# A change to a kernel

A Trainium2 kernel in raw Bass. Each change is traced through the code before it is run; then its result is given, and at the end why.

## The kernel

This version passes the check below. Parts that the changes do not touch are left out, as marked.

~~~python
from contextlib import ExitStack
import numpy as np
import concourse.bass as bass
from concourse import mybir
F32 = mybir.dt.float32
F32R = mybir.dt.float32r
I32 = mybir.dt.int32
ALU = mybir.AluOpType
ACT = mybir.ActivationFunctionType
TABLES = 26
FEATURES = TABLES + 1
SLOTS = 32
COLUMNS = 14
PAIR_PARTS = 4
HOT = (0, 2, 1, 7, 13, 16, 19, 21, 23, 25)
HOT_PARTS = (10, 10, 8, 8, 8, 8, 8, 8, 8, 8)
STEPS = ((0, 8, 2), (0, 0, 8), (1, 8, 2), (1, 0, 8)) + tuple((n, 0, 8) for n in range(2, len(HOT)))
STEP_PARTS = 8
GATHERED = tuple(i for i in range(TABLES) if i not in HOT)
UNIT, BLOCK = 32, 64
TOGETHER = 4
GROUPS = len(GATHERED) // TOGETHER
UNITS_PER_TILE = 4
GATHERS = UNITS_PER_TILE * GROUPS
RING = 4
TURN_EARLY = {5 + u: u for u in range(7)}
EARLY = len(TURN_EARLY)
WARM = (4, 4, 4, 2)
FEATURE_OF = (0, *(1 + i for i in HOT), *(1 + i for i in GATHERED))
# ... lines 30 to 42 left out
FREE_ROWS = ((27, 5, 0, 4), (59, 5, 0, 4), (91, 5, 0, 3), (123, 3, 0, 3), (64, 64, 3, 1))
def dense_places():
    return [(p, i) for row, rows, part, parts in FREE_ROWS for p in range(row, row + rows) for i in range(part, part + parts)]
def pieces():
    whole = [(n * BLOCK, BLOCK) for n in range(7)]
    return whole + [(7 * BLOCK, UNIT), (7 * BLOCK + UNIT, UNIT)]
PIECES = pieces()
def pieces_through(sample):
    return sum(first + count <= sample for first, count in PIECES)
def dlrm_program(nc, ids, gathered_tables, hot_ids, hot_tables, dense_t, w_pairs, w_again, w2, columns, last_rows, late_rows, y):
    dim, batch = dense_t.shape
    P = 128
    tiles, units, blocks = batch // P, batch // UNIT, batch // BLOCK
    tile_blocks, quads = P // BLOCK, BLOCK // 4
    hidden1, hidden2 = w_pairs.shape[2], w2.shape[1]
    n1, n2 = hidden1 // P, hidden2 // P
    n_hot = len(HOT)
    table_ring, ids_ring, unit_ring = 6, 6, 8
    n_steps = len(STEPS)
    hot_list = [(n, c) for n, (of, first, count) in enumerate(STEPS) for c in range(count)]
    act_share = [i for i, (n, c) in enumerate(hot_list) if c == 5]
    assert GROUPS == 4 and len(GATHERED) % TOGETHER == 0 and hidden1 == 512 and 1 + n_hot + len(GATHERED) == FEATURES
    with ExitStack() as ctx:
        def sbuf(name, shape, dt=F32):
            return ctx.enter_context(nc.sbuf_tensor(name, shape, dt))
        def psum(name, shape):
            return ctx.enter_context(nc.psum_tensor(name, shape, F32))
        def sem(name):
            return ctx.enter_context(nc.semaphore(name))
        ids_sb = sbuf("ids_sb", [P, tiles + 1, GATHERS], I32)
        row_at = sbuf("row_at", [P, tiles, GATHERS], I32)
        rows = sbuf("rows", [P, unit_ring, GROUPS, dim])
        whole_t = sbuf("whole_t", [P, 1 + n_hot, batch])
        features_t = sbuf("features_t", [P, RING * BLOCK, SLOTS])
        pairs = sbuf("pairs", [P, 2, 2, PAIR_PARTS, P])
        late_sb = sbuf("late_sb", [P, PAIR_PARTS], I32)
        w_pairs_sb = sbuf("w_pairs_sb", [P, PAIR_PARTS, hidden1])
        w_again_sb = sbuf("w_again_sb", [P, PAIR_PARTS, hidden1])
        w2_sb = sbuf("w2_sb", [P, n1, hidden2])
        b1_sb = sbuf("b1_sb", [P, n1])
        last_rows_sb = sbuf("last_rows_sb", [P, 2, hidden2])
        hidden1_t = sbuf("hidden1_t", [P, n1, P])
        biased2 = sbuf("biased2", [P, 2, hidden2])
        weighed2 = sbuf("weighed2", [P, 2, hidden2])
        y_columns = sbuf("y_columns", [P, tiles])
        y_rows = sbuf("y_rows", [tiles, P])
        ident = sbuf("ident", [P, P])
        row_ids = sbuf("row_ids", [P, 2, max(HOT_PARTS)])
# ... lines 91 to 98 left out
        layer1_ps = psum("layer1_ps", [P, 512])
        layer2_ps = psum("layer2_ps", [P, 512])
        ids_in, dense_in, rows_found = sem("ids_in"), sem("dense_in"), sem("rows_found")
        hot_ids_in = [sem(f"hot_ids_in{n}") for n in range(n_hot)]
        hot_in = [sem(f"hot_in{n}") for n in range(n_steps)]
        weights_in, pair_weights_in = sem("weights_in"), sem("pair_weights_in")
        w_summed, start_zeroed = sem("w_summed"), sem("start_zeroed")
        w_banked = sem("w_banked")
        ident_zeroed, ident_made, row_ids_made = sem("ident_zeroed"), sem("ident_made"), sem("row_ids_made")
        hi_made, hi_banked, lo_made, distance_made = sem("hi_made"), sem("hi_banked"), sem("lo_made"), sem("distance_made")
        one_hot_dve, one_hot_act = sem("one_hot_dve"), sem("one_hot_act")
        step_used, whole_made = sem("step_used"), sem("whole_made")
        dense_joined = [sem(f"dense_joined{t}") for t in range(tiles)]
        rows_in = [sem(f"rows_in{u}") for u in range(units)]
        first_ids_in = sem("first_ids_in")
        last_rows_in = sem("last_rows_in")
        turned, placed = sem("turned"), sem("placed")
        whole_placed, first_placed = sem("whole_placed"), sem("first_placed")
        gram_done, pairs_act, pairs_dve, folded = sem("gram_done"), sem("pairs_act"), sem("pairs_dve"), sem("folded")
        layer1_done, layer1_out = sem("layer1_done"), sem("layer1_out")
        layer2_done, layer2_biased = sem("layer2_done"), sem("layer2_biased")
        y_out, y_turned, y_copied, y_stored = sem("y_out"), sem("y_turned"), sem("y_copied"), sem("y_stored")
        n_pair_loads, n_other_loads = 2, 4
        slots = features_t[:, :, :].rearrange("p b s -> p s b")
        first_gathered = 1 + n_hot
        def ring_at(n):
            return n % RING * BLOCK
        flat_features = features_t[:, :, :].rearrange("p b s -> p (b s)")
        def turned_at(u):
            return turn_ps[:, u % 2, :]
        def unit_columns(u):
            at = ring_at(u // 2) + u % 2 * UNIT
            return features_t[:, at:at + UNIT, first_gathered:FEATURES]
        def turned_unit(u):
            return turned_at(u).rearrange("p (b s) -> p b s", s=TOGETHER * GROUPS)
        last_turned = turned_at(units)[:, 0:UNIT * TOGETHER].rearrange("p (b s) -> p b s", s=TOGETHER)
        def pair_block(n, j, k):
            count = len(range(k, COLUMNS, 4))
            first, size = PIECES[n]
            b, nq = first % P + j, size // 4
            at = 2 * COLUMNS * (j % 2)
            src = gram_ps[32 * j:32 * j + FEATURES, n % 2, 0:nq, at:at + 2 * COLUMNS].rearrange("p q (h c) -> p q h c", h=2)
            src = src[:, :, :, k:k + 4 * (count - 1) + 1:4].rearrange("p q h i -> p h i q")
            return pairs[32 * k:32 * k + FEATURES, first // P % 2, :, 0:count, b:b + 4 * (nq - 1) + 1:4], src
        def quadrants_of_act(n):
            return (0,) if n == 7 else (0, 1)
        def hot_bank(n):
            return gram_ps[:, (n + n_hot) % 2, 0:quads // 2, :].rearrange("p q c -> p (q c)")
        banks = [layer1_ps[:, :], layer2_ps[:, :], gram_ps[:, 0, quads // 2:, :].rearrange("p q c -> p (q c)")]
        weight_banks = [layer1_ps[:, :], layer2_ps[:, :]]
        banked = [(n, c, min(count - c, 4)) for n, (of, first, count) in enumerate(STEPS) for c in range(0, count, 4)]
        def banked_before(n):
            return len([at for at in banked if at[0] < n])
        def columns_of(c, count):
            return slice(c * dim, (c + count) * dim)
        def row_id(n, c):
            of, first, count = STEPS[n]
            return row_ids[:, int(HOT_PARTS[of] != STEP_PARTS), first + c:first + c + 1]
        def last_of_table(n):
            return n + 1 == n_steps or STEPS[n + 1][0] != STEPS[n][0]
        def one_hot_at(i):
            n, c = hot_list[i]
            return one_hot[:, n % 2, c, :]
        def parts_made(n, of_act):
            return len([i for i, (m, c) in enumerate(hot_list) if m < n and (i in act_share) == of_act])
        layer1_at = [layer1_ps[:, m * P:(m + 1) * P] for m in range(n1)]
        layer2_at = [layer2_ps[:, h * hidden2:(h + 1) * hidden2] for h in range(2)]
        spare = gram_ps[:, 1, quads // 2:quads // 2 + 2, :].rearrange("p q c -> p (q c)")
        last_layer1_at = [layer1_ps[:, 0:P], turn_ps[:, 0, 0:P], turn_ps[:, 1, 0:P], spare]
        y_rows_at = layer1_ps[0:tiles, P:2 * P]
        def table_of(n):
            of, first, count = STEPS[n]
            at = (sum(HOT_PARTS[:of]) + first) * dim
            return hot_tables[:, at:at + count * dim]
        with nc.Block() as block:
            @block.sync
            def _(sp):
                sp.dma_start(ids_sb[:, 0:2, :], ids[:, 0:2, :]).then_inc(first_ids_in, 16)
                for n, (of, first, count) in enumerate(STEPS):
                    if n == 2:
                        sp.wait_ge(hot_in[0], 16)
                    if of != STEPS[n - 1][0] or n == 0:
                        if of >= ids_ring:
                            sp.wait_ge(one_hot_dve, parts_made(n - ids_ring + 1, False))
                            sp.wait_ge(one_hot_act, parts_made(n - ids_ring + 1, True))
                        sp.dma_start(hot_ids_sb[:, of % ids_ring, :], hot_ids[of:of + 1, :].broadcast_to([P, batch])).then_inc(hot_ids_in[of], 16)
                    if n >= table_ring:
                        sp.wait_ge(lo_made, banked_before(n - table_ring + 1))
                    if n >= 2:
                        sp.dma_start(table_sb[:, n % table_ring, 0:count * dim], table_of(n)).then_inc(hot_in[n], 16)
                    if n == 3:
                        sp.dma_start(ids_sb[:, 2:, :], ids[:, 2:, :]).then_inc(ids_in, 16)
                sp.dma_start(whole_t[:, 0, :], dense_t).then_inc(dense_in, 16)
                sp.dma_start(w_pairs_sb[:, :, :], w_pairs).then_inc(pair_weights_in, 16)
                sp.dma_start(w_again_sb[:, :, :], w_again).then_inc(pair_weights_in, 16)
                sp.dma_start(w2_sb[:, :, :], w2.rearrange("(c p) n -> p c n", p=P)).then_inc(weights_in, 16)
                sp.dma_start(last_rows_sb[:, :, :], last_rows.broadcast_to([P, 2, hidden2])).then_inc(weights_in, 16)
                def join_dense(t):
                    at = 0
                    for row, rows, part, parts in FREE_ROWS:
                        sp.dma_start(pairs[row:row + rows, t % 2, 0, part:part + parts, :],
                                     dense_t[at:at + rows * parts, t * P:(t + 1) * P].rearrange("(r i) b -> r i b", i=parts)
                                     ).then_inc(dense_joined[t], 16)
                        at += rows * parts
                sp.wait_ge(start_zeroed, 3)
                join_dense(0)
                join_dense(1)
                for t in range(tiles - 2):
                    sp.wait_ge(layer1_done, (t + 1) * n1)
                    join_dense(t + 2)
                sp.wait_ge(y_copied, 1)
                sp.dma_start(y.rearrange("(t p) o -> t (p o)", p=P), y_rows[:, :]).then_inc(y_stored, 16)
                sp.wait_ge(y_stored, 16)
            @block.gpsimd
            def _(pool):
                nc.gpsimd.memset(ident[:, :], 0.0).then_inc(ident_zeroed, 1)
                for kind, parts in enumerate((STEP_PARTS, max(HOT_PARTS))):
                    nc.gpsimd.iota(row_ids[:, kind, 0:parts], pattern=[[1, parts]], base=0, channel_multiplier=parts,
                                   allow_small_or_imprecise_dtypes=True).then_inc(row_ids_made, 1)
                pool.wait_ge(ident_zeroed, 1)
                nc.gpsimd.affine_select(out=ident[:, :], in_=ident[:, :], compare_op=ALU.not_equal, fill=1.0,
                                        base=0, pattern=[[-1, P]], channel_multiplier=1).then_inc(ident_made, 1)
                for t in range(tiles):
                    pool.wait_ge(rows_found, 1 + min(t, 1))
                    for h in range(UNITS_PER_TILE):
                        u = UNITS_PER_TILE * t + h
                        if unit_ring <= u < unit_ring + EARLY:
                            pool.wait_ge(step_used, [n for n, early in TURN_EARLY.items() if early == u - unit_ring][0] + 1)
                        elif u >= unit_ring + EARLY:
                            pool.wait_ge(turned, u - unit_ring - EARLY + 1)
                        for m in range(GROUPS):
                            at = h * GROUPS + m
                            pool.indirect_dma_start(rows[:, u % unit_ring, m, :], None, gathered_tables,
                                                    bass.IndirectOffsetOnAxis(ap=row_at[:, t, at:at + 1], axis=0)
                                                    ).then_inc(last_rows_in if t == tiles - 1 and at == GATHERS - 1
                                                               else rows_in[UNITS_PER_TILE * t + h], 16)
            @block.scalar
            def _(act):
                act.dma_start(table_sb[:, 0, 0:STEPS[0][2] * dim], table_of(0)).then_inc(hot_in[0], 16)
                act.dma_start(table_sb[:, 1, :], table_of(1)).then_inc(hot_in[1], 16)
                act.dma_start(b1_sb[:, :], columns).then_inc(weights_in, 16)
                act.dma_start(late_sb[:, :], late_rows).then_inc(weights_in, 16)
                def place_unit(u):
                    if u // 2 >= RING:
                        act.wait_ge(gram_done, u // 2 - RING + 1)
                    if u >= EARLY:
                        act.wait_ge(turned, u - EARLY + 1)
                    else:
                        act.wait_ge(step_used, [n for n, early in TURN_EARLY.items() if early == u][0] + 1)
                    act.copy(unit_columns(u), turned_unit(u)).then_inc(placed, 1)
                def place_last_unit():
                    u, most = units - 1, TOGETHER * (GROUPS - 1)
                    act.wait_ge(gram_done, u // 2 - RING + 1)
                    act.wait_ge(turned, u - EARLY + 1)
                    act.copy(unit_columns(u)[:, :, 0:most], turned_unit(u)[:, :, 0:most]).then_inc(placed, 1)
                    act.wait_ge(turned, u - EARLY + 2)
                    act.copy(unit_columns(u)[:, :, most:], last_turned).then_inc(placed, 1)
                def act_part(n):
                    at = [hot_list[i][0] for i in act_share].index(n)
                    return at, act_share[at]
                def distance_part(n):
                    of = STEPS[n][0]
                    at, i = act_part(n)
                    act.wait_ge(hot_ids_in[of], 16)
                    if at >= 2:
                        act.wait_ge(one_hot_act, at - 1)
                    nc.scalar.activation(distance[:, at % 2, :], hot_ids_sb[:, of % ids_ring, :], ACT.Abs, scale=-1.0,
                                         bias=row_id(*hot_list[i])).then_inc(distance_made, 1)
                def one_hot_part(n):
                    at, i = act_part(n)
                    if n >= 2:
                        act.wait_ge(step_used, n - 1)
                    act.wait_ge(distance_made, at + 1)
                    nc.scalar.activation(one_hot_at(i), distance[:, at % 2, :], ACT.Relu, scale=-1.0,
                                         bias=1.0).then_inc(one_hot_act, 1)
                def high_part(n):
                    act.wait_ge(hot_in[n], 16)
                    if n >= 3:
                        act.wait_ge(step_used, n - 2)
                    own = columns_of(0, STEPS[n][2])
                    nc.scalar.activation(table_hi[:, n % 3, own], table_sb[:, n % table_ring, own], ACT.Copy).then_inc(hi_made, 1)
                def bank_high(n):
                    for at, (step, c, count) in enumerate(banked):
                        if step == n:
                            if at >= 3:
                                act.wait_ge(lo_made, at - 2)
                            act.wait_ge(hi_made, n + 1)
                            nc.scalar.activation(banks[at % 3][:, 0:count * dim], table_hi[:, n % 3, columns_of(c, count)].bitcast(F32),
                                                 ACT.Copy).then_inc(hi_banked, 1)
                def copy_whole(n):
                    of = STEPS[n][0]
                    act.wait_ge(step_used, n + 1)
                    for first, end in ((0, BLOCK), (BLOCK, RING * BLOCK)) if of == n_hot - 1 else ((0, RING * BLOCK),):
                        act.copy(features_t[:, first:end, 1 + of], hot_bank(of)[:, first:end]).then_inc(first_placed, 1)
                    nc.scalar.activation(whole_t[:, 1 + of, RING * BLOCK:], hot_bank(of)[:, RING * BLOCK:], ACT.Copy).then_inc(whole_made, 1)
                def bank_weights(parts):
                    act.wait_ge(pair_weights_in, 16 * n_pair_loads)
                    for i in parts:
                        if i < 2:
                            act.wait_ge(lo_made, len(banked))
                        else:
                            act.wait_ge(w_summed, i - 1)
                        nc.scalar.activation(weight_banks[i % 2], w_again_sb[:, i, :], ACT.Copy).then_inc(w_banked, 1)
                high_part(0)
                bank_high(0)
                high_part(1)
# ... lines 305 to 312 left out
                for n in range(2, n_steps):
# ... lines 314 to 320 left out
                        distance_part(n + 1)
                    if n + 2 < n_steps:
                        bank_high(n + 2)
                    if n == n_steps - 1:
                        bank_weights((0, 1))
                    if n - 1 in TURN_EARLY:
                        place_unit(TURN_EARLY[n - 1])
                    if n == n_steps - 1:
                        bank_weights((2, 3))
                copy_whole(n_steps - 1)
                place_unit(TURN_EARLY[n_steps - 1])
                place_unit(7)
                def pairs_of_act(n, quadrants=(0, 1)):
                    act.wait_ge(gram_done, n + 1)
                    for j in quadrants:
                        for k in range(4):
                            last = act.copy(*pair_block(n, j, k))
                    if j == quadrants_of_act(n)[-1]:
                        last.then_inc(pairs_act, 1)
                def layer1_relu(t, at):
                    if t >= 1:
                        act.wait_ge(layer2_done, t)
                    for m in range(n1):
                        if t < tiles - 1:
                            act.wait_ge(layer1_done, (t + 1) * n1)
                        else:
                            act.wait_ge(layer1_done, t * n1 + m + 1)
                        nc.scalar.activation(hidden1_t[:, m, :], at[m], ACT.Relu, bias=b1_sb[:, m:m + 1]).then_inc(layer1_out, 1)
# ... lines 349 to 371 left out
                layer1_relu(tiles - 1, last_layer1_at)
                act.wait_ge(y_turned, 1)
                act.copy(y_rows[:, :], y_rows_at).then_inc(y_copied, 1)
            @block.vector
            def _(dve):
                nc.vector.memset(features_t[:, :, FEATURES:SLOTS], 0.0).then_inc(start_zeroed, 1)
                dve.wait_ge(first_ids_in, 16)
                nc.vector.tensor_tensor(row_at[:, 0, :], ids_sb[:, 1, :], ids_sb[:, 0, :], ALU.add).then_inc(rows_found, 1)
                dve.wait_ge(row_ids_made, 2)
                def find_other_rows():
                    dve.wait_ge(ids_in, 16)
                    starts = ids_sb[:, 0:1, :].broadcast_to([P, tiles - 1, GATHERS])
                    nc.vector.tensor_tensor(row_at[:, 1:, :], ids_sb[:, 2:, :], starts, ALU.add).then_inc(rows_found, 1)
                def place_whole(n):
                    dve.wait_ge(gram_done, n - RING + 1)
                    at = ring_at(n)
                    nc.vector.tensor_copy(slots[:, 0:first_gathered, at:at + BLOCK],
                                          whole_t[:, :, n * BLOCK:(n + 1) * BLOCK]).then_inc(whole_placed, 1)
                def low_pieces(n, pieces):
                    for at in [at for at, (step, c, count) in enumerate(banked) if step == n][pieces]:
                        step, c, count = banked[at]
                        own = columns_of(c, count)
                        dve.wait_ge(hi_banked, at + 1)
                        nc.vector.tensor_tensor(table_lo[:, n % 3, own], table_sb[:, n % table_ring, own],
                                                banks[at % 3][:, 0:count * dim], ALU.subtract).then_inc(lo_made, 1)
                first_piece, second_piece = slice(0, 1), slice(1, None)
                for i, (n, c) in enumerate(hot_list):
                    of = STEPS[n][0]
                    if c == 0:
                        dve.wait_ge(hot_ids_in[of], 16)
                        if n >= 2:
                            dve.wait_ge(step_used, n - 1)
# ... lines 404 to 414 left out
                    if n == n_steps - 1 and c in (1, 4):
                        nc.vector.memset(pairs[:, c // 4, :, :, :], 0.0).then_inc(start_zeroed, 1)
                    if n + 1 < n_steps and n > 0:
                        if c == (7 if n == 1 else min(2, STEPS[n][2] - 1)):
                            low_pieces(n + 1, first_piece)
                        if c == (7 if n == 1 else min(6, STEPS[n][2] - 1)):
                            low_pieces(n + 1, second_piece)
                dve.wait_ge(dense_in, 16)
                nc.vector.tensor_copy(slots[:, 0, 0:RING * BLOCK], whole_t[:, 0, 0:RING * BLOCK]).then_inc(whole_placed, RING)
                for n in range(PAIR_PARTS):
                    dve.wait_ge(w_banked, n + 1)
                    nc.vector.tensor_tensor(w_pairs_sb[:, n, :], w_pairs_sb[:, n, :], weight_banks[n % 2], ALU.add).then_inc(w_summed, 1)
                dve.wait_ge(whole_made, n_hot)
                def pairs_of_dve(n):
                    dve.wait_ge(gram_done, n + 1)
                    for j in [j for j in range(4) if j not in quadrants_of_act(n)]:
                        for k in range(4):
                            last = nc.vector.tensor_copy(*pair_block(n, j, k))
                    last.then_inc(pairs_dve, 1)
                def fold(n):
                    dve.wait_ge(pairs_act, n + 1)
                    dve.wait_ge(pairs_dve, n + 1)
                    first, size = PIECES[n]
                    dve.wait_ge(dense_joined[first // P], 16 * len(FREE_ROWS))
                    b = first % P
                    both = pairs[:, first // P % 2, :, :, b:b + size]
                    late = late_sb[:, :].rearrange("p (i o) -> p i o", o=1).broadcast_to([P, PAIR_PARTS, size])
                    nc.vector.copy_predicated(both[:, 0], late, both[:, 1]).then_inc(folded, 1)
                def score(t):
                    dve.wait_ge(layer2_done, t + 1)
                    nc.vector.tensor_tensor(biased2[:, t % 2, :], layer2_at[t % 2], last_rows_sb[:, 0, :], ALU.add).then_inc(layer2_biased, 1)
                    dve.wait_ge(layer2_biased, t + 1)
                    nc.vector.scalar_tensor_tensor(weighed2[:, t % 2, :], biased2[:, t % 2, :], 0.0, last_rows_sb[:, 1, :], ALU.max, ALU.mult,
                                                   accum_out=y_columns[:, t:t + 1]).then_inc(y_out, 1)
                dve.wait_ge(weights_in, 16 * n_other_loads)
                pairs_of_dve(0)
                pairs_of_dve(1)
                fold(0)
                fold(1)
                place_whole(4)
                pairs_of_dve(2)
                fold(2)
                pairs_of_dve(3)
                fold(3)
                place_whole(5)
                score(0)
                pairs_of_dve(4)
                fold(4)
                place_whole(6)
                pairs_of_dve(5)
                fold(5)
                place_whole(7)
                score(1)
                pairs_of_dve(6)
                pairs_of_dve(7)
# ... lines 470 to 476 left out
            def _(pe):
                def turn_unit(u):
                    if u >= 2:
                        pe.wait_ge(placed, u - 1)
                    pe.wait_ge(rows_in[u], 16 * GROUPS)
                    for m in range(GROUPS):
                        out = turned_unit(u)[:, :, m * TOGETHER:(m + 1) * TOGETHER].rearrange("p b s -> p s b")
                        last = nc.tensor.transpose(out, rows[:, u % unit_ring, m, :], ident[:, :])
                    if u >= EARLY:
                        last.then_inc(turned, 1)
                def turn_last_unit():
                    u = units - 1
                    pe.wait_ge(placed, u - 1)
                    pe.wait_ge(rows_in[u], 16 * (GROUPS - 1))
                    for m in range(GROUPS - 1):
                        out = turned_unit(u)[:, :, m * TOGETHER:(m + 1) * TOGETHER].rearrange("p b s -> p s b")
                        last = nc.tensor.transpose(out, rows[:, u % unit_ring, m, :], ident[:, :])
                    last.then_inc(turned, 1)
                    pe.wait_ge(placed, u)
                    pe.wait_ge(last_rows_in, 16)
                    nc.tensor.transpose(last_turned.rearrange("p b s -> p s b"), rows[:, u % unit_ring, GROUPS - 1, :], ident[:, :]).then_inc(turned, 1)
                def products(n):
                    first, size = PIECES[n]
                    of = first // BLOCK
                    pe.wait_ge(whole_placed, of + 1)
                    pe.wait_ge(first_placed, n_hot + min(of, 1))
                    pe.wait_ge(placed, (first + size) // UNIT + (first + size == batch))
                    if n < 2:
                        pe.wait_ge(whole_made, n_hot - 1 + n)
                    else:
                        pe.wait_ge(pairs_act, n - 1)
                        pe.wait_ge(pairs_dve, n - 1)
                    for q in range(size // 4):
                        for h in range(2):
                            b = ring_at(of) + first % BLOCK + q * 4 + 2 * h
                            last = nc.tensor.matmul(gram_ps[64 * h:64 * h + SLOTS + FEATURES, n % 2, q, 0:4 * COLUMNS],
                                                    flat_features[:, b * SLOTS:b * SLOTS + SLOTS + FEATURES],
                                                    features_t[:, b:b + 2, 0:2 * COLUMNS], start=True, stop=True)
                    last.then_inc(gram_done, 1)
                def layer1_pairs(t, m, at):
                    pe.wait_ge(folded, pieces_through((t + 1) * P))
                    for i in range(PAIR_PARTS):
                        last = nc.tensor.matmul(at[m], w_pairs_sb[:, i, m * P:(m + 1) * P], pairs[:, t % 2, 0, i, :],
                                                start=(i == 0), stop=(i == PAIR_PARTS - 1))
                    last.then_inc(layer1_done, 1)
                def layer1(t, parts):
                    if t >= 1:
                        pe.wait_ge(layer1_out, t * n1)
                    for m in parts:
                        layer1_pairs(t, m, layer1_at)
                def layer2(t):
                    if t >= 1:
                        pe.wait_ge(layer2_biased, t)
                    for i in range(n1):
                        if t == tiles - 1:
                            pe.wait_ge(layer1_out, t * n1 + i + 1)
                        elif i == 0:
                            pe.wait_ge(layer1_out, (t + 1) * n1)
                        last = nc.tensor.matmul(layer2_at[t % 2], hidden1_t[:, i, :], w2_sb[:, i, :],
                                                start=(i == 0), stop=(i == n1 - 1))
                    last.then_inc(layer2_done, 1)
                pe.wait_ge(ident_made, 1)
                for copies in WARM:
                    idents = ident[:, :].rearrange("p (o c) -> p o c", o=1).broadcast_to([P, copies, P])
                    nc.tensor.matmul(turn_ps[:, 1, 0:copies * P], ident[:, :], idents, start=True, stop=True)
                for i, (n, c) in enumerate(hot_list):
                    of, first, count = STEPS[n]
                    if c == STEP_PARTS - 2 and n in TURN_EARLY:
                        turn_unit(TURN_EARLY[n])
                    if c == 0 and of >= 2:
                        pe.wait_ge(whole_made, of - 1)
                    if c == 0:
                        pe.wait_ge(hi_made, n + 1)
                    if c % 4 == 0:
                        pe.wait_ge(lo_made, banked.index((n, c, min(count - c, 4))) + 1)
                    if i in act_share:
                        pe.wait_ge(one_hot_act, act_share.index(i) + 1)
                    else:
                        pe.wait_ge(one_hot_dve, i + 1 - len([a for a in act_share if a < i]))
                    own = columns_of(c, 1)
                    begins, ends = n == 0 or of != STEPS[n - 1][0], last_of_table(n)
# ... lines 558 to 560 left out
                                            start=False, stop=(ends and c == count - 1))
                    if c == count - 1:
                        last.then_inc(step_used, 1)
                turn_unit(7)
                products(0)
                products(1)
                turn_unit(8)
                products(2)
                turn_unit(9)
                pe.wait_ge(w_summed, PAIR_PARTS)
                layer1(0, (0, 1, 2, 3))
                products(3)
# ... lines 573 to 590 left out
                layer2(2)
                for m in range(n1):
                    layer1_pairs(tiles - 1, m, last_layer1_at)
                layer2(tiles - 1)
                pe.wait_ge(y_out, tiles)
                nc.tensor.matmul(y_rows_at, y_columns[:, :], ident[:, :], start=True, stop=True).then_inc(y_turned, 1)
def kernel(**inputs):
    import numpy as _np
    import concourse.bacc as _bacc
    from concourse import mybir as _mybir
    from concourse.bass_utils import run_bass_kernel_spmd as _run
    nc = _bacc.Bacc("TRN2", target_bir_lowering=False, num_devices=1)
    arrays = {}
    def give(name, a):
        a = _np.ascontiguousarray(a)
        arrays[f"in_{name}"] = a
        return nc.dram_tensor(f"in_{name}", a.shape, _mybir.dt.from_np(a.dtype), kind="ExternalInput").ap()
    w1 = _np.asarray(inputs["W_top1"])
    dim = inputs["r_dense_features"].shape[1]
    pair_row = {}
    for a in range(FEATURES):
        for b in range(a + 1, FEATURES):
            pair_row[a, b] = dim + len(pair_row)
    w_pairs = _np.zeros((128, PAIR_PARTS, w1.shape[1]), w1.dtype)
    late_rows = _np.zeros((128, PAIR_PARTS), _np.int32)
    for p, i, pair, late in pair_places():
        late_rows[p, i] = late
        if pair is not None:
            w_pairs[p, i] = w1[pair_row[tuple(sorted(FEATURE_OF[s] for s in pair))]]
    w_again = _np.zeros_like(w_pairs)
    for d, (p, i) in enumerate(dense_places()):
        w_pairs[p, i] = w1[d]
        w_again[p, i] = w1[dim + len(pair_row) + d]
    columns = _np.asarray(inputs["b_top1"]).reshape(-1, 128).T
    last_rows = _np.stack([_np.asarray(inputs[n]).reshape(-1) for n in ("b_top2", "W_top3")])[None]
    tables = [_np.asarray(inputs[f"tbl_{i}"]) for i in range(TABLES)]
    ids = _np.asarray(inputs["ids"])
    by_unit = ids[:, list(GATHERED)].reshape(-1, UNITS_PER_TILE, UNIT, GROUPS, TOGETHER)
    by_unit = by_unit.transpose(4, 2, 0, 1, 3).reshape(128, -1, UNITS_PER_TILE * GROUPS)
    starts = _np.cumsum([0] + [tables[i].shape[0] for i in GATHERED])[:-1].astype(_np.int32)
    unit_starts = _np.tile(_np.repeat(starts.reshape(GROUPS, TOGETHER).T, UNIT, axis=0), UNITS_PER_TILE)
    table_starts = unit_starts.astype(_np.int32)
    hot_tables = []
    for i, parts in zip(HOT, HOT_PARTS):
        padded = _np.zeros((128 * parts, dim), w1.dtype)
        padded[:tables[i].shape[0]] = tables[i]
        hot_tables.append(padded.reshape(128, parts * dim))
    args = [
        give("ids", _np.concatenate([table_starts[:, None], by_unit], axis=1)),
        give("gathered_tables", _np.concatenate([tables[i] for i in GATHERED])),
        give("hot_ids", ids.T[list(HOT)]),
        give("hot_tables", _np.concatenate(hot_tables, axis=1)),
        give("dense_t", _np.asarray(inputs["r_dense_features"]).T),
        give("w_pairs", w_pairs),
        give("w_again", w_again),
        give("w2", inputs["W_top2"]),
        give("columns", columns),
        give("last_rows", last_rows),
        give("late_rows", late_rows),
    ]
    y = nc.dram_tensor("y", (inputs["ids"].shape[0], 1), _mybir.dt.float32, kind="ExternalOutput").ap()
    dlrm_program(nc, *args, y)
    r = _run(nc, [arrays], core_ids=[0])
    return r.results[0]["y"]
~~~

## The check

Each version is built for the chip and then run in the instruction-level simulator with its race detector on. The run must end, and the outputs must be finite and agree with the reference within bounds. A version can fail by a data race, a semaphore race, a deadlock, NaN or inf, wrong values, a read of memory that it has not written, or a refusal by the build. The simulator fills memory that was never written with NaN and refuses most reads of bytes that still belong to an earlier tile.

## Change 1, to the kernel above

~~~diff
--- before.py
+++ after.py
@@ -22,8 +22,7 @@
 GROUPS = len(GATHERED) // TOGETHER
 UNITS_PER_TILE = 4
 GATHERS = UNITS_PER_TILE * GROUPS
-RING = 4
-TURN_EARLY = {5 + u: u for u in range(7)}
+TURN_EARLY = {4 + u: u for u in range(8)}
 EARLY = len(TURN_EARLY)
 WARM = (4, 4, 4, 2)
 FEATURE_OF = (0, *(1 + i for i in HOT), *(1 + i for i in GATHERED))
@@ -57,7 +56,7 @@
     hidden1, hidden2 = w_pairs.shape[2], w2.shape[1]
     n1, n2 = hidden1 // P, hidden2 // P
     n_hot = len(HOT)
-    table_ring, ids_ring, unit_ring = 6, 6, 8
+    table_ring, ids_ring, unit_ring = 5, 4, 8
     n_steps = len(STEPS)
     hot_list = [(n, c) for n, (of, first, count) in enumerate(STEPS) for c in range(count)]
     act_share = [i for i, (n, c) in enumerate(hot_list) if c == 5]
@@ -72,8 +71,8 @@
         ids_sb = sbuf("ids_sb", [P, tiles + 1, GATHERS], I32)
         row_at = sbuf("row_at", [P, tiles, GATHERS], I32)
         rows = sbuf("rows", [P, unit_ring, GROUPS, dim])
-        whole_t = sbuf("whole_t", [P, 1 + n_hot, batch])
-        features_t = sbuf("features_t", [P, RING * BLOCK, SLOTS])
+        dense_sb = sbuf("dense_sb", [P, batch])
+        features_t = sbuf("features_t", [P, batch, SLOTS])
         pairs = sbuf("pairs", [P, 2, 2, PAIR_PARTS, P])
         late_sb = sbuf("late_sb", [P, PAIR_PARTS], I32)
         w_pairs_sb = sbuf("w_pairs_sb", [P, PAIR_PARTS, hidden1])
@@ -82,8 +81,9 @@
         b1_sb = sbuf("b1_sb", [P, n1])
         last_rows_sb = sbuf("last_rows_sb", [P, 2, hidden2])
         hidden1_t = sbuf("hidden1_t", [P, n1, P])
-        biased2 = sbuf("biased2", [P, 2, hidden2])
-        weighed2 = sbuf("weighed2", [P, 2, hidden2])
+        biased2 = sbuf("biased2", [P, hidden2])
+        weighed2 = sbuf("weighed2", [P, hidden2])
+        ones = sbuf("ones", [1, P])
         y_columns = sbuf("y_columns", [P, tiles])
         y_rows = sbuf("y_rows", [tiles, P])
         ident = sbuf("ident", [P, P])
@@ -103,32 +103,28 @@
         hot_in = [sem(f"hot_in{n}") for n in range(n_steps)]
         weights_in, pair_weights_in = sem("weights_in"), sem("pair_weights_in")
         w_summed, start_zeroed = sem("w_summed"), sem("start_zeroed")
-        w_banked = sem("w_banked")
+        ones_made = sem("ones_made")
         ident_zeroed, ident_made, row_ids_made = sem("ident_zeroed"), sem("ident_made"), sem("row_ids_made")
         hi_made, hi_banked, lo_made, distance_made = sem("hi_made"), sem("hi_banked"), sem("lo_made"), sem("distance_made")
         one_hot_dve, one_hot_act = sem("one_hot_dve"), sem("one_hot_act")
-        step_used, whole_made = sem("step_used"), sem("whole_made")
+        step_used, hot_placed = sem("step_used"), sem("hot_placed")
         dense_joined = [sem(f"dense_joined{t}") for t in range(tiles)]
         rows_in = [sem(f"rows_in{u}") for u in range(units)]
         first_ids_in = sem("first_ids_in")
         last_rows_in = sem("last_rows_in")
         turned, placed = sem("turned"), sem("placed")
-        whole_placed, first_placed = sem("whole_placed"), sem("first_placed")
+        dense_placed = sem("dense_placed")
         gram_done, pairs_act, pairs_dve, folded = sem("gram_done"), sem("pairs_act"), sem("pairs_dve"), sem("folded")
         layer1_done, layer1_out = sem("layer1_done"), sem("layer1_out")
         layer2_done, layer2_biased = sem("layer2_done"), sem("layer2_biased")
         y_out, y_turned, y_copied, y_stored = sem("y_out"), sem("y_turned"), sem("y_copied"), sem("y_stored")
         n_pair_loads, n_other_loads = 2, 4
-        slots = features_t[:, :, :].rearrange("p b s -> p s b")
         first_gathered = 1 + n_hot
-        def ring_at(n):
-            return n % RING * BLOCK
         flat_features = features_t[:, :, :].rearrange("p b s -> p (b s)")
         def turned_at(u):
             return turn_ps[:, u % 2, :]
         def unit_columns(u):
-            at = ring_at(u // 2) + u % 2 * UNIT
-            return features_t[:, at:at + UNIT, first_gathered:FEATURES]
+            return features_t[:, u * UNIT:(u + 1) * UNIT, first_gathered:FEATURES]
         def turned_unit(u):
             return turned_at(u).rearrange("p (b s) -> p b s", s=TOGETHER * GROUPS)
         last_turned = turned_at(units)[:, 0:UNIT * TOGETHER].rearrange("p (b s) -> p b s", s=TOGETHER)
@@ -145,7 +141,6 @@
         def hot_bank(n):
             return gram_ps[:, (n + n_hot) % 2, 0:quads // 2, :].rearrange("p q c -> p (q c)")
         banks = [layer1_ps[:, :], layer2_ps[:, :], gram_ps[:, 0, quads // 2:, :].rearrange("p q c -> p (q c)")]
-        weight_banks = [layer1_ps[:, :], layer2_ps[:, :]]
         banked = [(n, c, min(count - c, 4)) for n, (of, first, count) in enumerate(STEPS) for c in range(0, count, 4)]
         def banked_before(n):
             return len([at for at in banked if at[0] < n])
@@ -156,6 +151,8 @@
             return row_ids[:, int(HOT_PARTS[of] != STEP_PARTS), first + c:first + c + 1]
         def last_of_table(n):
             return n + 1 == n_steps or STEPS[n + 1][0] != STEPS[n][0]
+        def steps_through(table):
+            return len([at for at in STEPS if at[0] <= table])
         def one_hot_at(i):
             n, c = hot_list[i]
             return one_hot[:, n % 2, c, :]
@@ -179,8 +176,8 @@
                         sp.wait_ge(hot_in[0], 16)
                     if of != STEPS[n - 1][0] or n == 0:
                         if of >= ids_ring:
-                            sp.wait_ge(one_hot_dve, parts_made(n - ids_ring + 1, False))
-                            sp.wait_ge(one_hot_act, parts_made(n - ids_ring + 1, True))
+                            sp.wait_ge(one_hot_dve, parts_made(steps_through(of - ids_ring), False))
+                            sp.wait_ge(one_hot_act, parts_made(steps_through(of - ids_ring), True))
                         sp.dma_start(hot_ids_sb[:, of % ids_ring, :], hot_ids[of:of + 1, :].broadcast_to([P, batch])).then_inc(hot_ids_in[of], 16)
                     if n >= table_ring:
                         sp.wait_ge(lo_made, banked_before(n - table_ring + 1))
@@ -188,11 +185,13 @@
                         sp.dma_start(table_sb[:, n % table_ring, 0:count * dim], table_of(n)).then_inc(hot_in[n], 16)
                     if n == 3:
                         sp.dma_start(ids_sb[:, 2:, :], ids[:, 2:, :]).then_inc(ids_in, 16)
-                sp.dma_start(whole_t[:, 0, :], dense_t).then_inc(dense_in, 16)
+                sp.dma_start(dense_sb[:, :], dense_t).then_inc(dense_in, 16)
                 sp.dma_start(w_pairs_sb[:, :, :], w_pairs).then_inc(pair_weights_in, 16)
                 sp.dma_start(w_again_sb[:, :, :], w_again).then_inc(pair_weights_in, 16)
                 sp.dma_start(w2_sb[:, :, :], w2.rearrange("(c p) n -> p c n", p=P)).then_inc(weights_in, 16)
                 sp.dma_start(last_rows_sb[:, :, :], last_rows.broadcast_to([P, 2, hidden2])).then_inc(weights_in, 16)
+                sp.dma_start(b1_sb[:, :], columns).then_inc(weights_in, 16)
+                sp.dma_start(late_sb[:, :], late_rows).then_inc(weights_in, 16)
                 def join_dense(t):
                     at = 0
                     for row, rows, part, parts in FREE_ROWS:
@@ -200,7 +199,7 @@
                                      dense_t[at:at + rows * parts, t * P:(t + 1) * P].rearrange("(r i) b -> r i b", i=parts)
                                      ).then_inc(dense_joined[t], 16)
                         at += rows * parts
-                sp.wait_ge(start_zeroed, 3)
+                sp.wait_ge(start_zeroed, 4)
                 join_dense(0)
                 join_dense(1)
                 for t in range(tiles - 2):
@@ -236,11 +235,7 @@
             def _(act):
                 act.dma_start(table_sb[:, 0, 0:STEPS[0][2] * dim], table_of(0)).then_inc(hot_in[0], 16)
                 act.dma_start(table_sb[:, 1, :], table_of(1)).then_inc(hot_in[1], 16)
-                act.dma_start(b1_sb[:, :], columns).then_inc(weights_in, 16)
-                act.dma_start(late_sb[:, :], late_rows).then_inc(weights_in, 16)
                 def place_unit(u):
-                    if u // 2 >= RING:
-                        act.wait_ge(gram_done, u // 2 - RING + 1)
                     if u >= EARLY:
                         act.wait_ge(turned, u - EARLY + 1)
                     else:
@@ -248,7 +243,6 @@
                     act.copy(unit_columns(u), turned_unit(u)).then_inc(placed, 1)
                 def place_last_unit():
                     u, most = units - 1, TOGETHER * (GROUPS - 1)
-                    act.wait_ge(gram_done, u // 2 - RING + 1)
                     act.wait_ge(turned, u - EARLY + 1)
                     act.copy(unit_columns(u)[:, :, 0:most], turned_unit(u)[:, :, 0:most]).then_inc(placed, 1)
                     act.wait_ge(turned, u - EARLY + 2)
@@ -288,17 +282,8 @@
                 def copy_whole(n):
                     of = STEPS[n][0]
                     act.wait_ge(step_used, n + 1)
-                    for first, end in ((0, BLOCK), (BLOCK, RING * BLOCK)) if of == n_hot - 1 else ((0, RING * BLOCK),):
-                        act.copy(features_t[:, first:end, 1 + of], hot_bank(of)[:, first:end]).then_inc(first_placed, 1)
-                    nc.scalar.activation(whole_t[:, 1 + of, RING * BLOCK:], hot_bank(of)[:, RING * BLOCK:], ACT.Copy).then_inc(whole_made, 1)
-                def bank_weights(parts):
-                    act.wait_ge(pair_weights_in, 16 * n_pair_loads)
-                    for i in parts:
-                        if i < 2:
-                            act.wait_ge(lo_made, len(banked))
-                        else:
-                            act.wait_ge(w_summed, i - 1)
-                        nc.scalar.activation(weight_banks[i % 2], w_again_sb[:, i, :], ACT.Copy).then_inc(w_banked, 1)
+                    for first, end in ((0, BLOCK), (BLOCK, batch)) if of == n_hot - 1 else ((0, batch),):
+                        act.copy(features_t[:, first:end, 1 + of], hot_bank(of)[:, first:end]).then_inc(hot_placed, 1)
                 high_part(0)
                 bank_high(0)
                 high_part(1)
@@ -321,15 +306,10 @@
                         distance_part(n + 1)
                     if n + 2 < n_steps:
                         bank_high(n + 2)
-                    if n == n_steps - 1:
-                        bank_weights((0, 1))
                     if n - 1 in TURN_EARLY:
                         place_unit(TURN_EARLY[n - 1])
-                    if n == n_steps - 1:
-                        bank_weights((2, 3))
                 copy_whole(n_steps - 1)
                 place_unit(TURN_EARLY[n_steps - 1])
-                place_unit(7)
                 def pairs_of_act(n, quadrants=(0, 1)):
                     act.wait_ge(gram_done, n + 1)
                     for j in quadrants:
@@ -374,19 +354,15 @@
                 act.copy(y_rows[:, :], y_rows_at).then_inc(y_copied, 1)
             @block.vector
             def _(dve):
-                nc.vector.memset(features_t[:, :, FEATURES:SLOTS], 0.0).then_inc(start_zeroed, 1)
+                nc.vector.memset(features_t[:, 0:batch // 2, FEATURES:SLOTS], 0.0).then_inc(start_zeroed, 1)
                 dve.wait_ge(first_ids_in, 16)
                 nc.vector.tensor_tensor(row_at[:, 0, :], ids_sb[:, 1, :], ids_sb[:, 0, :], ALU.add).then_inc(rows_found, 1)
+                nc.vector.memset(features_t[:, batch // 2:, FEATURES:SLOTS], 0.0).then_inc(start_zeroed, 1)
                 dve.wait_ge(row_ids_made, 2)
                 def find_other_rows():
                     dve.wait_ge(ids_in, 16)
                     starts = ids_sb[:, 0:1, :].broadcast_to([P, tiles - 1, GATHERS])
                     nc.vector.tensor_tensor(row_at[:, 1:, :], ids_sb[:, 2:, :], starts, ALU.add).then_inc(rows_found, 1)
-                def place_whole(n):
-                    dve.wait_ge(gram_done, n - RING + 1)
-                    at = ring_at(n)
-                    nc.vector.tensor_copy(slots[:, 0:first_gathered, at:at + BLOCK],
-                                          whole_t[:, :, n * BLOCK:(n + 1) * BLOCK]).then_inc(whole_placed, 1)
                 def low_pieces(n, pieces):
                     for at in [at for at, (step, c, count) in enumerate(banked) if step == n][pieces]:
                         step, c, count = banked[at]
@@ -420,11 +396,10 @@
                         if c == (7 if n == 1 else min(6, STEPS[n][2] - 1)):
                             low_pieces(n + 1, second_piece)
                 dve.wait_ge(dense_in, 16)
-                nc.vector.tensor_copy(slots[:, 0, 0:RING * BLOCK], whole_t[:, 0, 0:RING * BLOCK]).then_inc(whole_placed, RING)
+                nc.vector.tensor_copy(features_t[:, :, 0], dense_sb[:, :]).then_inc(dense_placed, 1)
+                dve.wait_ge(pair_weights_in, 16 * n_pair_loads)
                 for n in range(PAIR_PARTS):
-                    dve.wait_ge(w_banked, n + 1)
-                    nc.vector.tensor_tensor(w_pairs_sb[:, n, :], w_pairs_sb[:, n, :], weight_banks[n % 2], ALU.add).then_inc(w_summed, 1)
-                dve.wait_ge(whole_made, n_hot)
+                    nc.vector.tensor_tensor(w_pairs_sb[:, n, :], w_pairs_sb[:, n, :], w_again_sb[:, n, :], ALU.add).then_inc(w_summed, 1)
                 def pairs_of_dve(n):
                     dve.wait_ge(gram_done, n + 1)
                     for j in [j for j in range(4) if j not in quadrants_of_act(n)]:
@@ -442,28 +417,28 @@
                     nc.vector.copy_predicated(both[:, 0], late, both[:, 1]).then_inc(folded, 1)
                 def score(t):
                     dve.wait_ge(layer2_done, t + 1)
-                    nc.vector.tensor_tensor(biased2[:, t % 2, :], layer2_at[t % 2], last_rows_sb[:, 0, :], ALU.add).then_inc(layer2_biased, 1)
-                    dve.wait_ge(layer2_biased, t + 1)
-                    nc.vector.scalar_tensor_tensor(weighed2[:, t % 2, :], biased2[:, t % 2, :], 0.0, last_rows_sb[:, 1, :], ALU.max, ALU.mult,
+                    biased = layer2_at[t % 2]
+                    if t < tiles - 1:
+                        nc.vector.tensor_tensor(biased2[:, :], layer2_at[t % 2], last_rows_sb[:, 0, :], ALU.add).then_inc(layer2_biased, 1)
+                        dve.wait_ge(layer2_biased, t + 1)
+                        biased = biased2[:, :]
+                    nc.vector.scalar_tensor_tensor(weighed2[:, :], biased, 0.0, last_rows_sb[:, 1, :], ALU.max, ALU.mult,
                                                    accum_out=y_columns[:, t:t + 1]).then_inc(y_out, 1)
+                nc.vector.memset(ones[:, :], 1.0).then_inc(ones_made, 1)
                 dve.wait_ge(weights_in, 16 * n_other_loads)
                 pairs_of_dve(0)
                 pairs_of_dve(1)
                 fold(0)
                 fold(1)
-                place_whole(4)
                 pairs_of_dve(2)
                 fold(2)
                 pairs_of_dve(3)
                 fold(3)
-                place_whole(5)
                 score(0)
                 pairs_of_dve(4)
                 fold(4)
-                place_whole(6)
                 pairs_of_dve(5)
                 fold(5)
-                place_whole(7)
                 score(1)
                 pairs_of_dve(6)
                 pairs_of_dve(7)
@@ -497,18 +472,16 @@
                     nc.tensor.transpose(last_turned.rearrange("p b s -> p s b"), rows[:, u % unit_ring, GROUPS - 1, :], ident[:, :]).then_inc(turned, 1)
                 def products(n):
                     first, size = PIECES[n]
-                    of = first // BLOCK
-                    pe.wait_ge(whole_placed, of + 1)
-                    pe.wait_ge(first_placed, n_hot + min(of, 1))
+                    if n < 2:
+                        pe.wait_ge(dense_placed, 1)
+                        pe.wait_ge(hot_placed, n_hot + n)
                     pe.wait_ge(placed, (first + size) // UNIT + (first + size == batch))
-                    if n < 2:
-                        pe.wait_ge(whole_made, n_hot - 1 + n)
-                    else:
+                    if n >= 2:
                         pe.wait_ge(pairs_act, n - 1)
                         pe.wait_ge(pairs_dve, n - 1)
                     for q in range(size // 4):
                         for h in range(2):
-                            b = ring_at(of) + first % BLOCK + q * 4 + 2 * h
+                            b = first + q * 4 + 2 * h
                             last = nc.tensor.matmul(gram_ps[64 * h:64 * h + SLOTS + FEATURES, n % 2, q, 0:4 * COLUMNS],
                                                     flat_features[:, b * SLOTS:b * SLOTS + SLOTS + FEATURES],
                                                     features_t[:, b:b + 2, 0:2 * COLUMNS], start=True, stop=True)
@@ -533,8 +506,13 @@
                         elif i == 0:
                             pe.wait_ge(layer1_out, (t + 1) * n1)
                         last = nc.tensor.matmul(layer2_at[t % 2], hidden1_t[:, i, :], w2_sb[:, i, :],
-                                                start=(i == 0), stop=(i == n1 - 1))
+                                                start=(i == 0 and t < tiles - 1), stop=(i == n1 - 1))
                     last.then_inc(layer2_done, 1)
+                def last_bias():
+                    pe.wait_ge(layer2_biased, tiles - 2)
+                    pe.wait_ge(weights_in, 16 * n_other_loads)
+                    pe.wait_ge(ones_made, 1)
+                    nc.tensor.matmul(layer2_at[(tiles - 1) % 2], ones[:, :], last_rows_sb[0:1, 0, :], start=True, stop=False)
                 pe.wait_ge(ident_made, 1)
                 for copies in WARM:
                     idents = ident[:, :].rearrange("p (o c) -> p o c", o=1).broadcast_to([P, copies, P])
@@ -544,7 +522,7 @@
                     if c == STEP_PARTS - 2 and n in TURN_EARLY:
                         turn_unit(TURN_EARLY[n])
                     if c == 0 and of >= 2:
-                        pe.wait_ge(whole_made, of - 1)
+                        pe.wait_ge(hot_placed, of - 1)
                     if c == 0:
                         pe.wait_ge(hi_made, n + 1)
                     if c % 4 == 0:
@@ -561,7 +539,6 @@
                                             start=False, stop=(ends and c == count - 1))
                     if c == count - 1:
                         last.then_inc(step_used, 1)
-                turn_unit(7)
                 products(0)
                 products(1)
                 turn_unit(8)
@@ -591,9 +568,10 @@
                 layer2(2)
                 for m in range(n1):
                     layer1_pairs(tiles - 1, m, last_layer1_at)
+                last_bias()
                 layer2(tiles - 1)
                 pe.wait_ge(y_out, tiles)
-                nc.tensor.matmul(y_rows_at, y_columns[:, :], ident[:, :], start=True, stop=True).then_inc(y_turned, 1)
+                nc.tensor.transpose(y_rows_at, y_columns[:, :], ident[:, :]).then_inc(y_turned, 1)
 def kernel(**inputs):
     import numpy as _np
     import concourse.bacc as _bacc
~~~

### Trace

1. The diff, in order.
   - `RING` goes. `TURN_EARLY` becomes {4..11: 0..7}, so `EARLY` is 8.
   - `table_ring` 6→5, `ids_ring` 6→4.
   - `whole_t` becomes `dense_sb`; `features_t` covers the whole batch; `biased2` and `weighed2` lose their second slot; `ones` is new.
   - Semaphores: `w_banked`, `whole_made`, `whole_placed`, `first_placed` go; `ones_made`, `hot_placed`, `dense_placed` come.
   - SP: new id-slot waits, two loads moved from ACT, `start_zeroed` threshold 4.
   - ACT: ring waits and `bank_weights` go; `copy_whole` writes all of `features_t`.
   - DVE: split memset, one dense copy, direct weight sum, no `place_whole`, changed `score`, memset of `ones`.
   - PE: `products` waits and addresses, `last_bias`, `layer2` start flag, no separate `turn_unit(7)`, final transpose.

2. Space. `PIECES` covers 7*64+64 = 512 samples; `tiles` = 4, `dim` = 128, and `hidden2` = 256 by the layer 2 halves. Printed tensors in bytes: 320+256+16384+2048+65536+8192+16+8192+8192+4096+16+2048+2048+1024+1024+512+16+512+512+80 = 121024. The declarations of `hot_ids_sb`, `table_sb`, `table_hi`, `table_lo`, `one_hot`, `distance` are left out. From their indexing in 4-byte types they come to 8192+20480+12288+12288+32768+4096 = 90112. The estimate is 211136, against about 208 KiB usable as the Trainium skill's SBUF page counts it. It fits by about 1,700 bytes; small alignment pads do not use that up.

3. Can an id slot be overwritten early? At `of` = 4 SP waits for `parts_made(steps_through(0), ...)`, and `steps_through(0)` = 2, so steps 0 and 1 are made. At `of` = 5 the bound is 4; at `of` = 9 (table 5) it is 8, including step 7. The ACT reader `distance_part` precedes its `one_hot_act`. Every reader of the slot is covered.

4. Table slots. Load 5 reuses slot 0 and waits `lo_made >= banked_before(1)` = 1. Load 11 reuses step 6's slot and waits for all pieces before step 7. A low piece follows `hi_banked`, which follows `hi_made`, so both readers have finished. Load n needs only work of step n-5, well behind its consumers, so no cycle appears there.

5. Early turns. PE turns unit 0 at step 4, part 6, and unit 7 at step 11. Unit 2 waits `placed >= 1`; ACT places unit 0 in iteration 5 after `step_used >= 5`. Unit 7 waits `placed >= 6`; unit 5 is placed in iteration 10 after `step_used >= 10`. ACT places unit 7 after `copy_whole(11)`. Pool's unit 8 waits `step_used >= 5` and unit 15 waits 12, both after the transpose reading the same rows slot. `find_other_rows` is called in left-out lines, so its exact place is not shown.

6. `turned`. Units 8..14 make 7, the last unit 8 and then 9. `place_unit(8)` waits 1; `place_last_unit` waits 8 and 9. `placed` ends at 17, which the last piece asks for: 16+1. These counts agree.

7. Features. Tables 0..8 give `hot_placed` 9, and table 9 gives 10 for samples 0..63 and 11 for the rest. `products(0)` waits 10, `products(1)` waits 11. Both also wait `dense_placed`, raised on DVE after both pad memsets. Before table `of`, PE waits `hot_placed >= of-1`, so table `of-2` has left the same bank. `products(0)` writes gram buffer 0; the second copy of table 9 reads buffer 1. No feature bytes are reused, so the removed ring waits guarded only the old ring.

8. Weights. `pair_weights_in >= 32` now stands on DVE before adding the two SBUF tensors, both starting in quadrant 0. PE still waits `w_summed >= 4`. The removed bank copies leave the layer banks free once `lo_made` is complete. `weights_in` still totals 64; ACT's read of `b1_sb` follows PE's `layer1_done`, which follows `folded`, which follows DVE's wait for 64.

9. `start_zeroed` gets two pad memsets and two pair memsets; SP's threshold 4 means all. The final transpose takes `[128, 4]` to `[4, 128]` in fp32, which is legal and follows `y_out >= 4`.

10. `score` and single slots. `biased2` and `weighed2` are used only by DVE, and VectorE is strict FIFO; the fused op waits for its own tile's `layer2_biased`. For tile 3 it reads one PSUM tensor and one SBUF tensor, which is allowed. The accumulator output still goes to its own column.

11. `last_bias` arithmetic. `ones` is `[1, 128]` and the row `[1, 256]`, so K = 1 and the output is `[128, 256]`. It begins the group, and the four matmuls of `layer2(3)` all carry start False, so the bias is added once. The waits for `weights_in` and `ones_made` cover both operands.

12. `last_bias` against `score(2)`. `layer2_at[0]` and `layer2_at[1]` are halves of the one 2 KiB bank `layer2_ps`. `pe.wait_ge(layer2_biased, tiles - 2)` asks for 2, meaning scores 0 and 1 have read. `score(2)` reads `layer2_at[0]` in all four quadrants once `layer2_done` is 3. Does something else order that read before the bias matmul writes `layer2_at[1]`? `layer2(3)` waits for `layer2_biased >= 3`, but it stands after `last_bias`. The old `layer2(t)` always waited for t, protecting the bank and not just the half.

13. The remaining possible edge is `layer1_pairs(3)`, which waits `folded >= 9`. It would order `score(2)` first only if DVE ran `score(2)` before `fold(8)`. Those lines (470 to 476) are left out. The printed pattern puts `score(0)` after `fold(3)` and `score(1)` after `fold(5)`, each after the following tile's folds. Continued, `score(2)` follows `fold(8)`, and `folded` = 9 says nothing about it. The Trainium skill's PSUM page makes a TensorE write and a VectorE read in one bank and quadrant a collision even at disjoint columns.

14. Weighing. Rings, counts, feature placement and space close on printed or inferred sizes. The sole open place is the bias matmul, one threshold short of protecting the shared bank. Nothing printed orders it against `score(2)`; only an unseen order on DVE could. Likely spacing in time, with sixteen matmuls between, gives no ordering. The forecast leans to a PSUM bank conflict, with a pass nearly as likely if the left-out order supplies the edge.

Verdict before the run: it fails with a data race (chance of passing: 47 in 100).

### Result

The version failed with a data race.

~~~text
PsumBankConflict: PSUM bank conflict (core 0): PE WRITE(layer2_ps) and the earlier DVE READ(layer2_ps) both use PSUM bank 7, partitions 0-31, and nothing orders them: the earlier instruction is DVE instruction #198 and engine PE is only synchronized with DVE instructions through #197.
Prior Instruction I-960 : DVE TensorTensor wait:S[layer2_done]>=3 out=[dt.float32@biased2_set:[[256, 128], [1, 256]]] in=[dt.float32@layer2_ps_set:[[512, 128], [1, 256]], dt.float32@last_rows_sb_set:[[512, 128], [1, 256]]] op=AluOpType.add  update:S[layer2_biased]++1
Current Instruction I-1751 :  PE Matmult wait:S[ones_made]>=1 out=[dt.float32@layer2_ps_set+256:[[512, 128], [1, 256]]] in=[dt.float32@last_rows_sb_set:[[512, 1], [1, 256]], dt.float32@ones_set:[[128, 1], [1, 128]]] start_tensor_calc=True stop_tensor_calc=False tile_size=(32, 128) tile_position=(0, 0) 
~~~

## Trying a fix

Step 12 found this fault, and step 14 called it one threshold short. I-1751 is the matmul of `last_bias`, writing `layer2_ps+256`; I-960 is the add of `score(2)`. `pe.wait_ge(layer2_biased, tiles - 2)` does not cover #198; the repair must cover it, and its increment makes 3.

~~~diff
--- before.py
+++ after.py
@@ -510,5 +510,5 @@
                     last.then_inc(layer2_done, 1)
                 def last_bias():
-                    pe.wait_ge(layer2_biased, tiles - 2)
+                    pe.wait_ge(layer2_biased, tiles - 1)
                     pe.wait_ge(weights_in, 16 * n_other_loads)
                     pe.wait_ge(ones_made, 1)
~~~

With `tiles` = 4 the wait asks for 3, which only the add of `score(2)` supplies, so its bank read ends before the bias matmul. That add needs `layer2(2)`, already issued, and `layer2(3)` asked for 3 anyway, so no new deadlock appears. The K = 1 matmul, the accumulation after it, the fused read from PSUM and the final transpose could still hide a second fault. Their printed waits close, so a pass is likely. Chance of passing: 91 in 100.

The patched version failed with a data race.

~~~text
RaceCondition: Single-core race (core 0)
WRITE(weighed2) without proper synchronization with prior op WRITE(weighed2) which is DVE instruction #199, but this WRITE is only synchronized with DVE instructions through #198.
Prior Instruction I-962 : DVE TensorScalarPtr wait:S[layer2_biased]>=3 out=[dt.float32@weighed2_set:[[256, 128], [1, 256]], dt.float32@y_columns_set+2:[[4, 128], [1, 1]]] in=[dt.float32@biased2_set:[[256, 128], [1, 256]], 0, dt.float32@last_rows_sb_set+256:[[512, 128], [1, 256]]] op0=AluOpType.max reverse0=False op1=AluOpType.mult reverse1=False apply_transpose=False is_tensor_scalar_addr=False is_scalar_tensor_tensor=True is_tensor_tensor_scan=False negate_second_output=False  update:S[y_out]++1
[cut]
~~~

### A second try, on top of the first

The bank conflict is gone; another fault, which it hid, now shows. The prior write, I-962, is DVE #199: the fused op of `score(2)`, writing `weighed2` and `y_columns` column 2. The current instruction's text is cut, but the write synchronized only through #198 fits the fused op of `score(3)`. For tiles 1 and 2, the wait on the tile's own add also covers the fused op before that add. Change 1 drops the add and its wait for tile 3 and folds `weighed2` to one slot. `layer2_done` brings back only the 3 adds that PE waited for. Step 10 rested on FIFO order, which the check does not take as ordering these two writes. The repair must wait for `y_out` 3; that keeps the single slot and the folded bias.

~~~diff
--- before.py
+++ after.py
@@ -423,4 +423,6 @@
                         dve.wait_ge(layer2_biased, t + 1)
                         biased = biased2[:, :]
+                    else:
+                        dve.wait_ge(y_out, t)
                     nc.vector.scalar_tensor_tensor(weighed2[:, :], biased, 0.0, last_rows_sb[:, 1, :], ALU.max, ALU.mult,
                                                    accum_out=y_columns[:, t:t + 1]).then_inc(y_out, 1)
~~~

At t = 3 the wait asks for 3, the increments of the fused ops of `score(0)`, `score(1)` and `score(2)`, all earlier on DVE, so it can end. The fourth increment follows the wait, and PE still asks for 4. Space is unchanged. What remains is the final transpose, the numbers from the K = 1 bias group, or a fault behind this one; the printed waits around them close, so a pass is likely. Chance of passing: 91 in 100.

The patched version passed the check.

The first patch's run no longer shows the bank conflict, and the last run confirms both waits together; the patched version was not run on a chip. The second wait, never tested without the first, cures the `weighed2` fault. No printed line reads `weighed2`, so on the printed code the order of its two writes cannot change an output; this wait orders scratch writes that the check will not leave unordered. Two `weighed2` slots, as before the change, could serve instead. "Their printed waits close" was false at `score(3)`. "only the 3 adds" is too narrow: synchronization reaches #198, earlier fused ops included.

## Why change 1 failed

The deciding rule is in the Trainium skill's PSUM page: TensorE writes and VectorE reads must be kept apart by bank and quadrant, even at disjoint columns. Before the change, the wait in `layer2(3)` for all three earlier adds stood before the first tile-3 write to the bank. If the two accesses overlap on a chip, that page gives a collision error and wrong read data. Whether they would meet in time was not measured.

The second rule is the check's: a single scratch slot that VectorE writes repeatedly needs each write ordered after the completion of the previous one, and it does not take VectorE's queue order alone for that. Before the change, two slots and an add with its own wait in every tile protected `weighed2`.

The trace in hindsight. The forecast was right: the first fault reported is the one that step 12 decided. It was not the whole of it, and step 14's "sole open place" is false: a second fault stood in `score(3)`.

Step 10 is false for tile 3: "the fused op waits for its own tile's `layer2_biased`". At t = 3 that wait is skipped, and the op waits for `layer2_done` at 4. The same step rests the single slot of `weighed2` on strict FIFO, and the first try's run shows that slot as a race. The patched version keeps the single slot and passes with the added wait.

Step 13 rested on left-out lines. The first message settles it: the wait for `folded` 9 does not bring PE past #197, so it does not cover the `score(2)` add. Step 2 inferred six left-out shapes; its sums recount to 121024, 90112 and 211136. The message confirms the 256 columns it assumed. The build having reached the simulator settles the space doubt.

To carry over. When a matmul that opens an accumulation group is moved ahead of the wait that used to precede the group, check that its own wait covers every earlier access by another engine to that PSUM bank in the quadrants it writes, the other half of the bank's columns included. When a change skips an instruction and its wait for one tile, check what else that wait ordered, such as reuse of a single scratch slot.
